# A change to a kernel

A Trainium2 kernel in Tile for eight cores. Each change is traced through the code before it is run; then its result is given, and at the end why.

## The inputs

From the reference program:

~~~python
kernel_name = 'mk_xattn_seq_d1_seqx_r2_03d48e'
~~~

The reference program's inputs, by name, type and shape, before any split over the cores:

~~~text
x: bfloat16 [4, 1024, 1024]
ctx_2048: bfloat16 [4, 1601, 1024]
mask_Bx1xSxS2_ff0: bfloat16 [4, 1, 1024, 1601]
L0_xattn_Wq: bfloat16 [1024, 1024]
L0_xattn_bq: bfloat16 [1024]
L0_xattn_Wk: bfloat16 [1024, 256]
L0_xattn_bk: bfloat16 [256]
L0_xattn_Wv: bfloat16 [1024, 256]
L0_xattn_bv: bfloat16 [256]
L0_xattn_Wo: bfloat16 [1024, 1024]
L0_xattn_bo: bfloat16 [1024]
L0_xattn_gamma: bfloat16 [1024]
L0_xattn_beta: bfloat16 [1024]
~~~

## The kernel

This version passes the check below. Parts that the changes do not touch are left out, as marked.

~~~python
from contextlib import ExitStack
from concourse import bass, mybir
from concourse.libnrt import PhysicalAddress, logical_to_physical_core_id
from concourse.kernels.custom_comms.mesh import tile_mesh_allgather_device
from concourse.masks import make_identity
from concourse.replica_groups import get_dma_mask_from_physical
F32 = mybir.dt.float32
BF16 = mybir.dt.bfloat16
AF = mybir.ActivationFunctionType
ALU = mybir.AluOpType
P = 128
S = 1601
NS = 13
H = 1024
LB = 4
EPS = 1e-6
NARMS = 128
PB = 22
PB2 = 17
SCALE = 32 ** -0.5
# ... lines 21 to 28 left out
def rows(s):
    return min(P, S - s * P)
def kernel(tc, ins, outs):
# ... lines 32 to 35 left out
    wq, wk, wv, wo = (ins["L0_xattn_W" + c] for c in "qkvo")
    bq, bk, bv, bo = (ins["L0_xattn_b" + c] for c in "qkvo")
# ... lines 38 to 41 left out
    with outer:
        const = outer.enter_context(tc.sbuf_pool(name="const", bufs=1))
        late = outer.enter_context(ExitStack())
        ec = es.enter_context
        outer.push(es)
        two = ec(tc.sbuf_pool(name="two", bufs=2))
        four = ec(tc.sbuf_pool(name="four", bufs=4))
        pp = ec(tc.sbuf_pool(name="pp", bufs=PB))
        ps_s = ec(tc.psum_pool(name="ps_s", bufs=3))
        ps_m = ec(tc.psum_pool(name="ps_m", bufs=1))
        x_sb = const.tile([P, LB, H], BF16, name="x_sb")
        wqp = const.tile([P, 2, 8, 4, P], BF16, name="wqp")
        wk_sb = const.tile([P, 8, 256], BF16, name="wk_sb")
        wv_sb = const.tile([P, 8, 256], BF16, name="wv_sb")
        brow = const.tile([10, P], BF16, name="brow")
        bvb = const.tile([P, 256], BF16, name="bvb")
        ctxT = const.tile([P, 8, NS * P], BF16, name="ctxT")
        KT = const.tile([P, 2, NS * P], BF16, name="KT")
# ... lines 60 to 74 stand in the diff
        pp2 = early.enter_context(tc.sbuf_pool(name="pp2", bufs=PB2, side="right"))
        ps2 = ExitStack()
        outer.push(ps2)
        ps_x = [ps2.enter_context(tc.psum_pool(name="ps_x", bufs=1))]
        x_r = x.rearrange("(b p) h -> p b h", p=P)
# ... lines 80 to 82 left out
        wo_r = wo[:, :].rearrange("(k p) n -> p k n", p=P)
# ... lines 84 to 87 left out
        def load_ctx(s):
            t = pp2.tile([P, H], BF16, name="q")
            ctx_nat[s] = t
            n = rows(s)
            ld(out=t[:n, :], in_=ctx[s * P : s * P + n, :])
        def load_mask(lb):
            t = two.tile([P, S], BF16, name="maskn")
            mask_nat[lb] = t
            ld(out=t[:], in_=mask[lb * P : (lb + 1) * P, :])
        def load_x(lb):
            ld(out=x_sb[:, lb, :], in_=x_r[:, lb, :])
        def load_wq(c, i):
            t = pp2.tile([P, H], BF16, name="q")
# ... lines 101 to 117 left out
        ld(out=bvb[:], in_=bv[None, :].to_broadcast([P, 256]))
# ... lines 119 to 121 left out
        load_x(1)
        for i in range(4):
            load_wq(1, i)
        nc.vector.memset(warm[:], 0.0)
        make_identity(nc, ident[:])
# ... lines 127 to 132 stand in the diff
        onat = {}
        flip = [0]
        now = [-1]
        def misc(shape, dt):
            flip[0] ^= 1
            pool = ps_x[0] if ps_x and flip[0] else ps_m
            return pool.tile(shape, dt, name="m")
        def chunks(n, cost, fn):
            return [(cost, lambda i=i: fn(i)) for i in range(n)]
        def warmup(n):
            t = ps_s.tile([P, 2, 512], F32, name="s")
            for i in range(n):
                nc.tensor.matmul(t[:, i % 2, :], warm[:, 0:P], warm[:], start=True, stop=True)
        def bias_item():
            t = misc([P, 10], BF16)
            nc.tensor.transpose(t[:], brow[:], ident[:10, :10])
            nc.vector.tensor_copy(biasc[:], t[:])
        def xt_item(lb, op=nc.vector.tensor_copy):
            def f(i):
                t = misc([P, 8, P], BF16)
                for k in range(8):
                    nc.tensor.transpose(t[:, k, :], x_sb[:, lb, k * P : (k + 1) * P], ident[:])
                xT[lb] = four.tile([P, 8, P], BF16, name="xT")
                op(xT[lb][:], t[:])
            return chunks(1, 1024, f)
        def ct_item(s, op=nc.vector.tensor_copy):
            def f(i):
                n = rows(s)
                t = misc([P, 8, P], BF16)
                src = ctx_nat.pop(s)
                for k in range(8):
                    nc.tensor.transpose(t[:, k, :n], src[:n, k * P : (k + 1) * P], ident[:n, :n])
                op(ctxT[:, :, s * P : s * P + n], t[:, :, :n])
            return chunks(1, 1024, f)
        def q_item(lb, c):
            st = {}
            def f(i):
                if i == 0:
                    st["t"] = misc([P, 4, P], F32)
                t = st["t"]
                for k in (2 * i, 2 * i + 1):
                    for g in range(4):
                        nc.tensor.matmul(t[:, g, :], wqp[:, c, k, g, :], xT[lb][:, k, :], start=(g == 0 and k == 0), stop=(g == 3 and k == 7))
                if i == 3:
                    q = two.tile([P, 4, P], BF16, name="QT", bufs=3)
                    QT[lb, c] = q
                    nc.vector.tensor_tensor(q[:], t[:], biasc[:, 4 * c : 4 * c + 4, None].to_broadcast([P, 4, P]), ALU.add)
            return chunks(4, 1024, f)
        def qg_item(lb, c, g):
            def f(i):
                t = misc([P, P], F32)
                for k in range(8):
                    nc.tensor.matmul(t[:], wqp[:, c, k, g, :], xT[lb][:, k, :], start=k == 0, stop=k == 7)
                if g == 0:
                    QT[lb, c] = two.tile([P, 4, P], BF16, name="QT", bufs=3)
                nc.vector.tensor_scalar(QT[lb, c][:, g, :], t[:], biasc[:, 4 * c + g : 4 * c + g + 1], None, ALU.add)
            return chunks(1, 1024, f)
        def k_item(ss, c):
            st = {}
            def f(i):
                if i == 0:
                    st["t"] = misc([P, 4, P], F32)
                t = st["t"]
                s = ss[i]
                n = rows(s)
                for k in range(8):
                    nc.tensor.matmul(t[:, i, :n], wk_sb[:, k, c * P : (c + 1) * P], ctxT[:, k, s * P : s * P + n], start=(i == 0 and k == 0), stop=(i == len(ss) - 1 and k == 7))
                if i == len(ss) - 1:
                    w = sum(rows(a) for a in ss)
                    nc.vector.tensor_scalar(KT[:, c, ss[0] * P : ss[0] * P + w], t[:].rearrange("p a b -> p (a b)")[:, 0:w], biasc[:, 8 + c : 9 + c], None, ALU.add)
            return chunks(len(ss), 1024, f)
        v_done = {}
        def v_item(ss, c):
            st = {}
            def f(i):
                if i == 0:
                    st["t"] = misc([P, 4, P], F32)
                t = st["t"]
                s = ss[i]
                n = rows(s)
                for k in range(8):
                    nc.tensor.matmul(t[:n, i, :], ctxT[:, k, s * P : s * P + n], wv_sb[:, k, c * P : (c + 1) * P], start=(i == 0 and k == 0), stop=(i == len(ss) - 1 and k == 7))
                if i == len(ss) - 1:
                    m = len(ss)
                    nc.vector.tensor_tensor(
                        V[:n, ss[0] : ss[0] + m, 4 * c : 4 * c + 4, 0:32],
                        t[:n, 0:m, :].rearrange("p a (h d) -> p a h d", h=4),
                        bvb[:n, None, c * P : (c + 1) * P].to_broadcast([n, m, P]).rearrange("p a (h d) -> p a h d", h=4),
                        ALU.add,
                    )
                    v_done.update({(x, c): now[0] for x in ss})
            return chunks(len(ss), 1024, f)
        def m_item(lb, half):
            def f(i):
                if half == 0:
                    emT[lb] = four.tile([P, NS, P], BF16, name="emT")
                ss = list(range(0, 8)) if half == 0 else list(range(8, NS))
                t = misc([P, 8, P], BF16)
                for i, s in enumerate(ss):
                    n = rows(s)
                    nc.tensor.transpose(t[:n, i, :], mask_nat[lb][:, s * P : s * P + n], ident[:])
                if half == 0:
                    nc.scalar.activation(emT[lb][:, 0:8, :], t[:], AF.Exp)
                else:
                    nc.scalar.activation(emT[lb][:, 8:12, :], t[:, 0:4, :], AF.Exp)
                    nc.scalar.activation(emT[lb][:65, 12, :], t[:65, 4, :], AF.Exp)
            return chunks(1, 1024 if half == 0 else 640, f)
        def mask_range(lb, i):
            hf, kind = divmod(i, 3)
            m = mask_nat[lb][:, hf * 801 : min(S, hf * 801 + 801)]
            d = two.tile([P, 801], BF16, name="mscr", bufs=1)[:, 0 : min(801, S - hf * 801)]
            acc = mcnt[:, kind, lb, hf : hf + 1]
            if kind == 0:
                nc.vector.tensor_scalar(d, m, MASK_LO, 0.0, ALU.is_lt, ALU.add, accum_out=acc)
            elif kind == 1:
                nc.vector.tensor_scalar(d, m, MASK_OFF, 0.0, ALU.is_le, ALU.add, accum_out=acc)
            else:
                nc.vector.tensor_scalar(d, m, MASK_HI, 0.0, ALU.is_gt, ALU.add, accum_out=acc)
# ... lines 251 to 305 stand in the diff
        stt = {}
# ... lines 307 to 329 stand in the diff
        def op_item(lb, hf):
            st = {}
            cs = slice(hf * 512, hf * 512 + 512)
            def f(i):
                if i == 0:
                    st["t"] = misc([P, 512], F32)
                t = st["t"]
                for k in (2 * i, 2 * i + 1):
                    nc.tensor.matmul(t[:], oT[lb][:, k, :], L["wo"][:, k, cs], start=k == 0, stop=k == 7)
                if i == 3:
                    if hf == 0:
                        stt[lb] = two.tile([P, 2, 6], F32, name="stt")
# ... lines 342 to 373 stand in the diff
                sb = fe(tc.sbuf_pool(name="f_sb", bufs=2))
                psa = fe(tc.psum_pool(name="f_psa", bufs=4))
                psb = fe(tc.psum_pool(name="f_psb", bufs=2))
                fe(tc.manual_schedule())
                mine = nc.dram_tensor("f_mine", [LB * P, H], BF16)
                every = nc.dram_tensor("f_every", [8 * LB * P, H], BF16)
                for lb in range(LB):
                    mk = sb.tile([P, S], BF16, name="mk")
                    nc.sync.dma_start(out=mk[:], in_=mask[lb * P : (lb + 1) * P, :])
                    t = psa.tile([P, 8, P], BF16, name="pa")
                    for k in range(8):
                        nc.tensor.transpose(t[:, k, :], x_sb[:, lb, k * P : (k + 1) * P], ident[:])
                    xt = sb.tile([P, 8, P], BF16, name="xt")
                    nc.vector.tensor_copy(xt[:], t[:])
                    on = sb.tile([P, 32, 32], BF16, name="on")
                    for c in range(2):
# ... lines 390 to 394 left out
                        nc.vector.tensor_tensor(q[:], t[:], biasc[:, 4 * c : 4 * c + 4, None].to_broadcast([P, 4, P]), ALU.add)
                        for j in range(4):
                            for g in range(4):
                                r = slice(32 * j, 32 * j + 32)
                                sc = sb.tile([P, S], F32, name="sc")
                                for s0 in range(0, S, 512):
                                    n = min(512, S - s0)
                                    t = psa.tile([P, 512], F32, name="pa")
                                    nc.tensor.matmul(t[:, :n], q[r, g, :], KT[r, c, s0 : s0 + n], start=True, stop=True)
                                    nc.vector.scalar_tensor_tensor(sc[:, s0 : s0 + n], t[:, :n], SCALE, mk[:, s0 : s0 + n], ALU.mult, ALU.add)
                                top = sb.tile([P, 1], F32, name="top")
                                nc.vector.tensor_reduce(top[:], sc[:], mybir.AxisListType.X, ALU.max, negate=True)
                                pr = sb.tile([P, S], BF16, name="pr")
                                nc.scalar.activation(pr[:], sc[:], AF.Exp, bias=top[:])
                                pT = sb.tile([P, NS, P], BF16, name="pT")
                                for ss in (range(0, 8), range(8, NS)):
                                    t = psa.tile([P, 8, P], BF16, name="pa")
                                    for i, s in enumerate(ss):
                                        n = rows(s)
                                        nc.tensor.transpose(t[:n, i, :], pr[:, s * P : s * P + n], ident[:])
                                        nc.vector.tensor_copy(pT[:n, s, :], t[:n, i, :])
                                a = psb.tile([P, 33], F32, name="pb")
                                for s in range(NS):
                                    n = rows(s)
                                    nc.tensor.matmul(a[:], pT[:n, s, :], V[:n, s, 4 * c + j, 0:33], start=s == 0, stop=s == NS - 1)
                                rz = sb.tile([P, 1], F32, name="rz")
                                nc.vector.reciprocal(rz[:], a[:, 32:33])
                                nc.vector.tensor_scalar(on[:, 16 * c + 4 * j + g, :], a[:, 0:32], rz[:], None, ALU.mult)
                    t = psa.tile([P, 8, P], BF16, name="pa")
                    for k in range(8):
                        nc.tensor.transpose(t[:, k, :], on[:].rearrange("p h d -> p (h d)")[:, k * P : (k + 1) * P], ident[:])
                    ot = sb.tile([P, 8, P], BF16, name="ot")
                    nc.vector.tensor_copy(ot[:], t[:])
                    y = sb.tile([P, H], F32, name="y")
                    st = sb.tile([P, 2, 6], F32, name="st")
                    nc.vector.tensor_tensor(y[:], x_sb[:, lb, :], L["bo"][:], ALU.add)
                    for hf in range(2):
                        cs = slice(hf * 512, hf * 512 + 512)
                        t = psa.tile([P, 512], F32, name="pa")
                        for k in range(8):
                            nc.tensor.matmul(t[:], ot[:, k, :], L["wo"][:, k, cs], start=k == 0, stop=k == 7)
                        nc.vector.tensor_tensor(y[:, cs], t[:], y[:, cs], ALU.add)
                        nc.vector.bn_stats(st[:, hf, :], y[:, cs])
                    mv = sb.tile([P, 2], F32, name="mv")
                    nc.vector.bn_aggr(mv[:], st[:].rearrange("p a b -> p (a b)"))
                    rs = sb.tile([P, 1], F32, name="rs")
                    nc.vector.tensor_scalar(rs[:], mv[:, 1:2], EPS, None, ALU.add)
                    nc.gpsimd.tensor_tensor(rs[:], rs[:], mhalf[:], ALU.pow)
                    nc.vector.scalar_tensor_tensor(y[:], y[:], mv[:, 0:1], L["ga"][:], ALU.subtract, ALU.mult)
                    ob = sb.tile([P, H], BF16, name="ob")
                    nc.vector.scalar_tensor_tensor(ob[:], y[:], rs[:, 0:1], L["be"][:], ALU.mult, ALU.add)
# ... lines 446 to 472 stand in the diff
            g.tensor_scalar(okm[:, n : 2 * n], z, RZ_HI, None, ALU.is_le)
            g.tensor_copy(okm[:, 2 * n : 2 * n + 4 * LB], mok[:].rearrange("p a b c -> p (a b c)"))
            ok = const.tile([P, 1], F32, name="ok")
            nc.vector.tensor_reduce(ok[:], okm[:], mybir.AxisListType.X, ALU.min)
            okb = const.tile([P, 1], BF16, name="okb")
            g.tensor_copy(okb[:], ok[:])
            t = ps_m.tile([1, 1], F32, name="m")
# ... lines 480 to 488 stand in the diff
            nc.gpsimd.tensor_scalar(bad[:], low[:], float(P), None, ALU.is_lt)
            return bad
        def run(item):
            for _, f in item:
                f()
        warmup(10)
        bias_item()
        run(ct_item(0))
        run(k_item([0], 0))
        run(xt_item(0))
        for k in range(8):
# ... lines 500 to 518 stand in the diff
                add(t, t + 1, qg_item(1, 0, (5, 6, 8, 9).index(t)))
            if t in (3, 7, 10):
                add(t, 99, v_item([(3, 7, 10).index(t)], 0))
        add(11, 12, m_item(1, 0))
        add(11, 13, m_item(1, 1))
        for ss in ((3, 4), (5, 6), (7, 8), (9, 10), (11,), (12,)):
            add(11, 99, v_item(ss, 0))
        add(16, 23, xt_item(2))
        add(17, 24, q_item(2, 0))
        add(22, 25, m_item(2, 0))
        add(22, 26, m_item(2, 1))
        quads = [(0, 1, 2, 3), (4, 5, 6, 7), (8, 9, 10, 11), (12,)]
        add(26, 40, k_item(quads[0], 1))
        add(27, 36, xt_item(3))
        add(27, 37, q_item(3, 0))
        add(27, 40, k_item(quads[1], 1))
        add(34, 38, m_item(3, 0))
        add(34, 39, m_item(3, 1))
        add(28, 45, k_item(quads[2], 1))
        add(28, 48, k_item(quads[3], 1))
        add(36, 50, q_item(0, 1))
# ... lines 540 to 561 stand in the diff
        for s in range(9, NS):
            at(s - 8, load_ctx, s)
        for i in range(6):
            at(12 + i, mask_range, 0, i)
        at(4, load_mask, 1)
        for i in range(8):
            at(14 + i, perm_wq, 1, i, nc.vector.tensor_copy)
        at(12, load_x, 2)
        at(12, load_x, 3)
        for i in range(6):
            at(21 + i, mask_range, 1, i)
        at(18, load_mask, 2)
        for i in range(6):
            at(31 + i, mask_range, 2, i)
        at(28, load_mask, 3)
# ... lines 577 to 590 stand in the diff
                if not av_pool:
                    ps2.close()
                    ps_x.clear()
                    av_pool.append(ec(tc.psum_pool(name="ps_a", bufs=1)))
                av_chunk(*av.pop(0))
                used += 264
                n -= 1
            while av7 and n > 0 and not work and av_ready(av7[0], t):
                av_chunk(*av7.pop(0))
                used += 264
                n -= 1
            return used
        def step_work(t, budget):
            now[0] = t
            for f, a in side.get(t, ()):
                f(*a)
            ended = 0
            if dveq:
                dveq.pop(0)()
            backlog = len(p_sb)
            left = budget - run_av(t, 2 if backlog < 18 else 3 if backlog < 26 else 4)
            while work:
                e, d, item, ready = work[0]
                late_ = any(w[1] <= t for w in work)
                if not late_ and (e > t or left < 512 or (ready and not ready()) or ended >= (3 if ps_x else 1)):
                    break
                c, f = item.pop(0)
                f()
                left -= c
                if not item:
                    work.pop(0)
                    ended += 1
            if left > 264:
                run_av(t, int(left // 264))
# ... lines 625 to 631 stand in the diff
                        av_chunk(*av.pop(0))
                else:
                    run(work.pop(0)[2])
        for t in range(NT):
# ... lines 636 to 639 left out
            if t > 0:
                mult(t - 1, 1)
            step_work(t, 2200)
            if t + 1 < NT:
# ... lines 644 to 689 stand in the diff
        unsafe = nc.values_load(bad[0:1, 0:1], min_val=0, max_val=1, skip_runtime_bounds_check_because="the comparison yields 0 or 1")
        with tc.If(unsafe != 0):
            true_max_path()
~~~

## The check

Each version is built for the chip and then run in the instruction-level simulator with its race detector on. The run must end, and the outputs must be finite and agree with the reference within bounds. A version can fail by a data race, a semaphore race, a deadlock, NaN or inf, wrong values, a read of memory that it has not written, or a refusal by the build. The simulator fills memory that was never written with NaN and refuses most reads of bytes that still belong to an earlier tile. Tile gives a tile its slot at its first write; tiles of one tag take their slots in the order in which the code first writes them, while other ready work may be reordered; a deadlock over slots is found when the kernel is built.

## Change 1, to the kernel above

~~~diff
--- before.py
+++ after.py
@@ -60,15 +60,18 @@
         V = const.tile([P, NS, 8, 34], BF16, name="V")
         biasc = const.tile([P, 10], F32, name="biasc")
         mhalf = const.tile([P, 1], F32, name="mhalf")
-        rzall = const.tile([P, LB, 32], F32, name="rzall")
+        epst = const.tile([P, 1], F32, name="epst")
+        rzall = const.tile([P, LB + 1, 32], F32, name="rzall")
         mok = const.tile([P, 2, LB, 2], F32, name="mok")
         mcnt = const.tile([P, 3, LB, 2], F32, name="mcnt")
         ones = const.tile([P, 1], BF16, name="ones")
         warm = const.tile([P, 512], BF16, name="warm")
         flags = const.tile([1, 8, 16], F32, name="flags")
         ident = const.tile([P, P], BF16, name="ident")
-        recv = [nc.dram_tensor(f"recv{lb}", [8, P, H], BF16) for lb in range(LB)]
-        cc = ec(tc.collective(replica_groups=[list(range(8))], shared_outs=[r[:] for r in recv] + [flags[:]], sems=LB + 1))
+        blocks = [(0, P), (P, P), (2 * P, P), (3 * P, 64), (3 * P + 64, 64)]
+        NB = len(blocks)
+        recv = [nc.dram_tensor(f"recv{i}", [8, n, H], BF16) for i, (_, n) in enumerate(blocks)]
+        cc = ec(tc.collective(replica_groups=[list(range(8))], shared_outs=[r[:] for r in recv] + [flags[:]], sems=NB + 7))
         ec(tc.manual_schedule())
         early = ExitStack()
         outer.push(early)
@@ -127,6 +130,8 @@
         nc.vector.memset(V[:, :, :, 32:33], 1.0)
         nc.vector.memset(mhalf[:], -0.5)
         nc.vector.memset(ones[:], 1.0)
+        nc.vector.memset(rzall[:], 1.0)
+        nc.vector.memset(epst[:], EPS)
         xT = {}
         QT = {}
         emT = {}
@@ -251,55 +256,83 @@
         def mask_ok():
             nc.vector.tensor_tensor(mok[:, 0], mcnt[:, 0], mcnt[:, 1], ALU.is_equal)
             nc.vector.tensor_scalar(mok[:, 1], mcnt[:, 2], 0.0, None, ALU.is_equal)
-        phases = [(0, 0), (1, 0), (2, 0), (3, 0), (0, 1), (1, 1), (2, 1), (3, 1)]
-        steps = [(lb, c, s) for lb, c in phases for s in range(NS)]
+        phases = [(0, 0, 0, P), (1, 0, 0, P), (2, 0, 0, P), (3, 0, 0, P), (0, 1, 0, P), (1, 1, 0, P), (2, 1, 0, P), (3, 1, 0, 64), (3, 1, 64, 64)]
+        steps = []
+        for ph, (lb, c, l0, nl) in enumerate(phases):
+            w = P // nl
+            for s0 in range(0, NS, w):
+                steps.append((ph, tuple(range(s0, min(NS, s0 + w)))))
         NT = len(steps)
+        first = [min(t for t in range(NT) if steps[t][0] == ph) for ph in range(len(phases))]
         s_ps = {}
         p_sb = {}
         def scores(t):
-            lb, c, s = steps[t]
-            n = rows(s)
+            ph, ss = steps[t]
+            lb, c, l0, nl = phases[ph]
             tl = [ps_s.tile([P, 2, 512], F32, name="s") for _ in range(2)]
-            for j in range(4):
-                r = slice(32 * j, 32 * j + 32)
-                nc.tensor.matmul(tl[j // 2][:n, j % 2, :], KT[r, c, s * P : s * P + n], QT[lb, c][r].rearrange("p g l -> p (g l)"), start=True, stop=True)
+            for i, s in enumerate(ss):
+                n = rows(s)
+                for j in range(4):
+                    r = slice(32 * j, 32 * j + 32)
+                    q = QT[lb, c][r, :, l0 : l0 + nl]
+                    o = tl[j // 2][:n, j % 2, i * 4 * nl : (i + 1) * 4 * nl]
+                    if nl == P:
+                        q = q.rearrange("p g l -> p (g l)")
+                    else:
+                        o = o.rearrange("p (g l) -> p g l", g=4)
+                    nc.tensor.matmul(o, KT[r, c, s * P : s * P + n], q, start=i == 0, stop=i == len(ss) - 1)
             s_ps[t] = tl
         def expo(t, h):
-            lb, c, s = steps[t]
-            n = rows(s)
+            ph, ss = steps[t]
+            nl = phases[ph][3]
+            n = rows(ss[0])
+            w = len(ss) * 4 * nl
             pool = pp2 if (t < NS and h == 1) else pp
-            p = pool.tile([P, 8, P], BF16, name="q" if pool is pp2 else "p")
+            p = pool.tile([P, 2, 512], BF16, name="q" if pool is pp2 else "p")
             p_sb[t, h] = p
-            nc.scalar.activation(p[:n].rearrange("p a l -> p (a l)"), s_ps[t][h][:n].rearrange("p a l -> p (a l)"), AF.Exp, scale=SCALE)
+            if w == 512:
+                nc.scalar.activation(p[:n].rearrange("p a l -> p (a l)"), s_ps[t][h][:n].rearrange("p a l -> p (a l)"), AF.Exp, scale=SCALE)
+            else:
+                nc.scalar.activation(p[:n, :, 0:w], s_ps[t][h][:n, :, 0:w], AF.Exp, scale=SCALE)
         def on_pool(t, h):
-            return h == 1 and t < NT - 6 and (t < 13 or t % 2 == 1)
+            return h == 1 and t < NT - 8 and (t < 13 or t % 2 == 1)
         def mult(t, h):
-            lb, c, s = steps[t]
-            n = rows(s)
+            ph, ss = steps[t]
+            lb, c, l0, nl = phases[ph]
             p = p_sb[t, h]
             eng = nc.gpsimd if on_pool(t, h) else nc.vector
-            eng.tensor_tensor(p[:n], p[:n], emT[lb][:n, s, None, :].to_broadcast([n, 8, P]), ALU.mult)
+            n = rows(ss[0])
+            if nl == P:
+                v = p[:n].rearrange("p a (g l) -> p (a g) l", l=P)
+                eng.tensor_tensor(v, v, emT[lb][:n, ss[0], None, :].to_broadcast([n, 8, P]), ALU.mult)
+            else:
+                for i, s in enumerate(ss):
+                    v = p[:n, :, i * 256 : i * 256 + 256].rearrange("p a (g l) -> p a g l", g=4)
+                    eng.tensor_tensor(v, v, emT[lb][:n, s, None, None, l0 : l0 + nl].to_broadcast([n, 2, 4, nl]), ALU.mult)
         av_ps = {}
         av_done = {}
-        def av_chunk(ph, h, s):
-            lb, c = phases[ph]
-            t = ph * NS + s
-            n = rows(s)
-            if s == 0:
-                pool = ps_m if (ph == 7 and h == 1) else av_pool[0]
+        def av_chunk(ph, h, t):
+            lb, c, l0, nl = phases[ph]
+            ss = steps[t][1]
+            if t == first[ph]:
+                pool = ps_m if (ph == 8 and h == 1) else av_pool[0]
                 av_ps[ph, h] = pool.tile([P, 8, 33], F32, name="m")
             a = av_ps[ph, h]
             p = p_sb.pop((t, h))
-            for i in range(8):
-                kv = 4 * c + 2 * h + i // 4
-                nc.tensor.matmul(a[:, i, :], p[:n, i, :], V[:n, s, kv, 0:33], start=(s == 0 and i == 0), stop=(s == NS - 1 and i == 7))
-            if s == NS - 1:
-                if lb not in onat:
-                    onat[lb] = four.tile([P, 32, 32], BF16, name="onat")
+            for si, s in enumerate(ss):
+                n = rows(s)
+                for i in range(8):
+                    kv = 4 * c + 2 * h + i // 4
+                    o = si * 4 * nl + (i % 4) * nl
+                    nc.tensor.matmul(a[:nl, i, :], p[:n, i // 4, o : o + nl], V[:n, s, kv, 0:33], start=(s == 0 and i == 0), stop=(s == NS - 1 and i == 7))
+            if ss[-1] == NS - 1:
+                key = lb if nl == P or c == 0 else (lb, l0)
+                if key not in onat:
+                    onat[key] = four.tile([P, 32, 32], BF16, name="onat") if nl == P else L["two"].tile([64, 32, 32], BF16, name="onh")
                 h0 = 16 * c + 8 * h
-                rz = rzall[:, lb, h0 : h0 + 8, None]
-                nc.vector.reciprocal(rz, a[:, :, 32:33])
-                nc.vector.tensor_tensor(onat[lb][:, h0 : h0 + 8, :], a[:, :, 0:32], rz.to_broadcast([P, 8, 32]), ALU.mult)
+                rz = rzall[:nl, lb + (l0 > 0), h0 : h0 + 8, None]
+                nc.vector.reciprocal(rz, a[:nl, :, 32:33])
+                nc.vector.tensor_tensor(onat[key][:, h0 : h0 + 8, :], a[:nl, :, 0:32], rz.to_broadcast([nl, 8, 32]), ALU.mult)
                 av_done[ph, h] = now[0]
         oT = {}
         yt = {}
@@ -307,23 +340,24 @@
         L = {}
         def open_late():
             early.close()
-            lp = late.enter_context(tc.sbuf_pool(name="late", bufs=1, side="right"))
+            L["one"] = lp = late.enter_context(tc.sbuf_pool(name="late", bufs=1, side="right"))
             L["two"] = late.enter_context(tc.sbuf_pool(name="late2", bufs=2, side="right"))
             for nm, shape in (("wo", [P, 8, H]), ("bo", [P, H]), ("ga", [P, H]), ("be", [P, H])):
                 L[nm] = lp.tile(shape, BF16, name="l_" + nm)
             ld(out=L["wo"][:], in_=wo_r)
             for nm, src in (("bo", bo), ("ga", gamma), ("be", beta)):
                 ld(out=L[nm][:], in_=src[None, :].to_broadcast([P, H]))
-        def ot_part(lb, k0, k1, pool, op):
-            if lb not in oT:
-                oT[lb] = L["two"].tile([P, 8, P], BF16, name="oT")
+        def ot_part(key, k0, k1, pool, op):
+            n = 64 if isinstance(key, tuple) else P
+            if key not in oT:
+                oT[key] = L["two"].tile([P, 8, P], BF16, name="oT", bufs=3)
             t = pool()
-            o = onat[lb][:].rearrange("p h d -> p (h d)")
+            o = onat[key][:].rearrange("p h d -> p (h d)")
             for k in range(k0, k1):
-                nc.tensor.transpose(t[:, k - k0, :], o[:, k * P : (k + 1) * P], ident[:])
-            op(oT[lb][:, k0:k1, :], t[:, 0 : k1 - k0, :])
-        def ot_item(lb, k0, k1):
-            return chunks(1, 128 * (k1 - k0), lambda i: ot_part(lb, k0, k1, lambda: misc([P, 8, P], BF16), nc.vector.tensor_copy))
+                nc.tensor.transpose(t[:, k - k0, :n], o[:, k * P : (k + 1) * P], ident[:n, :n])
+            op(oT[key][:, k0:k1, :n], t[:, 0 : k1 - k0, :n])
+        def ot_item(key, k0, k1):
+            return chunks(1, 128 * (k1 - k0), lambda i: ot_part(key, k0, k1, lambda: misc([P, 8, P], BF16), nc.vector.tensor_copy))
         def xb_pre(lb):
             yt[lb] = two.tile([P, H], F32, name="yt", bufs=1)
             nc.gpsimd.tensor_tensor(yt[lb][:], x_sb[:, lb, :], L["bo"][:], ALU.add)
@@ -342,32 +376,103 @@
                     nc.vector.tensor_tensor(yt[lb][:, cs], t[:], yt[lb][:, cs], ALU.add)
                     nc.vector.bn_stats(stt[lb][:, hf, :], yt[lb][:, cs])
                     if hf == 1:
-                        finish(lb)
+                        finish(lb, lb, P)
             return chunks(4, 1024, f)
-        def moments(lb):
+        yc = {}
+        def pre_item(hf):
+            lb = LB - 1
+            st = {}
+            cs = slice(hf * 512, hf * 512 + 512)
+            def f(i):
+                if i == 0:
+                    st["t"] = misc([P, 512], F32)
+                t = st["t"]
+                if i == 0:
+                    nc.tensor.matmul(t[:], ident[:], x_sb[:, lb, cs], start=True, stop=False)
+                    nc.tensor.matmul(t[:], ident[:], L["bo"][:, cs], start=False, stop=False)
+                else:
+                    for k in (2 * i - 2, 2 * i - 1):
+                        nc.tensor.matmul(t[:], oT[lb][:, k, :], L["wo"][:, k, cs], start=False, stop=k == 3)
+                if i == 2:
+                    if hf == 0:
+                        yc["hi"] = L["one"].tile([P, H], BF16, name="ychi")
+                        yc["lo"] = L["one"].tile([P, H], BF16, name="yclo")
+                    nc.vector.tensor_copy(yc["hi"][:, cs], t[:])
+                    nc.vector.tensor_tensor(yc["lo"][:, cs], t[:], yc["hi"][:, cs], ALU.subtract)
+            return chunks(3, 1024, f)
+        def yc_add(o, l0, hf):
+            cs = slice(hf * 512, hf * 512 + 512)
+            nc.tensor.matmul(o, ident[:, l0 : l0 + 64], yc["hi"][:, cs], start=True, stop=False)
+            nc.tensor.matmul(o, ident[:, l0 : l0 + 64], yc["lo"][:, cs], start=False, stop=False)
+        def oph_item(l0, hf):
+            key = (LB - 1, l0)
+            st = {}
+            cs = slice(hf * 512, hf * 512 + 512)
+            def f(i):
+                if i == 0:
+                    st["t"] = misc([P, 512], F32)
+                    yc_add(st["t"][:64], l0, hf)
+                    return
+                t = st["t"]
+                for k in (2 * i + 2, 2 * i + 3):
+                    nc.tensor.matmul(t[:64], oT[key][:, k, 0:64], L["wo"][:, k, cs], start=False, stop=k == 7)
+                if i == 2:
+                    if hf == 0:
+                        stt[key] = two.tile([P, 2, 6], F32, name="stt")
+                        yt[key] = two.tile([P, H], F32, name="yt", bufs=1)
+                    nc.vector.tensor_copy(yt[key][:64, cs], t[:64])
+                    nc.vector.bn_stats(stt[key][:64, hf, :], yt[key][:64, cs])
+                    if hf == 1:
+                        finish(key, LB - 1, 64)
+            return chunks(3, 1024, f)
+        def moments(key, n):
             mv = two.tile([P, 2], F32, name="mv")
-            nc.vector.bn_aggr(mv[:], stt[lb][:].rearrange("p a b -> p (a b)"))
+            nc.vector.bn_aggr(mv[:n], stt[key][:n].rearrange("p a b -> p (a b)"))
             ve = two.tile([P, 1], F32, name="ve")
-            nc.vector.tensor_scalar(ve[:], mv[:, 1:2], EPS, None, ALU.add)
+            nc.vector.tensor_scalar(ve[:n], mv[:n, 1:2], EPS, None, ALU.add)
             rs = two.tile([P, 1], F32, name="rs")
-            nc.gpsimd.tensor_tensor(rs[:], ve[:], mhalf[:], ALU.pow)
+            nc.gpsimd.tensor_tensor(rs[:n], ve[:n], mhalf[:n], ALU.pow)
             return mv, rs
         dveq = []
-        def finish(lb):
-            y = yt[lb]
+        def finish(key, blk, n):
+            y = yt[key]
             ob = L["two"].tile([P, H], BF16, name="ob")
             st = {}
             def mom():
-                st["m"] = moments(lb)
+                st["m"] = moments(key, n)
             def center(cs):
-                nc.vector.scalar_tensor_tensor(y[:, cs], y[:, cs], st["m"][0][:, 0:1], L["ga"][:, cs], ALU.subtract, ALU.mult)
+                nc.vector.scalar_tensor_tensor(y[:n, cs], y[:n, cs], st["m"][0][:n, 0:1], L["ga"][:n, cs], ALU.subtract, ALU.mult)
             def shift(cs):
-                nc.vector.scalar_tensor_tensor(ob[:, cs], y[:, cs], st["m"][1][:, 0:1], L["be"][:, cs], ALU.mult, ALU.add)
+                nc.vector.scalar_tensor_tensor(ob[:n, cs], y[:n, cs], st["m"][1][:n, 0:1], L["be"][:n, cs], ALU.mult, ALU.add)
             dveq.append(mom)
             for f in (center, shift):
                 for cs in (slice(0, 512), slice(512, 1024)):
                     dveq.append(lambda f=f, cs=cs: f(cs))
-            dveq.append(lambda: gather(lb, ob))
+            dveq.append(lambda: gather(blk, ob))
+        def gather(blk, ob):
+            r0, n = blocks[blk]
+            last = blk == NB - 1
+            for arm in tc.SwitchCoreId([mybir.EngineType.Pool, mybir.EngineType.SP], n=NARMS):
+                rank = arm.logical % 8
+                first_id = arm.logical - rank
+                phys = [logical_to_physical_core_id(first_id + r, arm.node_id_4, trn_type="TRN2") for r in range(8)]
+                masks = [get_dma_mask_from_physical(phys[r], phys[0]) for r in range(8)]
+                if rank == 0:
+                    nc.sync.dma_start(out=out[0, r0 : r0 + n, :], in_=ob[:n])
+                    if blk == 0:
+                        cc.wait_entry_barrier(synchronizes=[recv[blk][:]])
+                    if not last:
+                        total = sum(bin(m).count("1") for m in masks[1:])
+                        cc.wait_inc(cc.sems[blk], total, acquire=[recv[blk][:]])
+                    for r in range(1, 8):
+                        if last:
+                            cc.wait_inc(cc.sems[blk + r - 1], bin(masks[r]).count("1"), acquire=[recv[blk][r]])
+                        b = (r % 2) * 512 + r0
+                        nc.sync.dma_start(out=out[r // 2, b : b + n, :], in_=recv[blk][r])
+                else:
+                    to = PhysicalAddress.from_phys(phys[0])
+                    sem = cc.sems[blk + rank - 1 if last else blk]
+                    cc.remote_dma(recv[blk][rank], ob[:n], remote_sem=sem, pid=to.pnc, routing_id=to.rid, dma_engine_mask=masks[rank])
         def true_max_path():
             with ExitStack() as fs:
                 fe = fs.enter_context
@@ -446,27 +551,9 @@
                     nc.sync.dma_start(out=mine[lb * P : (lb + 1) * P, :], in_=ob[:])
                 tile_mesh_allgather_device(tc, every[:], mine[:], replica_groups=[list(range(8))])
                 nc.sync.dma_start(out=out[:, :, :].rearrange("b l h -> (b l) h"), in_=every[:])
-        def gather(lb, ob):
-            nc.sync.dma_start(out=out[0, lb * P : (lb + 1) * P, :], in_=ob[:])
-            got = cc.sems[lb]
-            for arm in tc.SwitchCoreId([mybir.EngineType.Pool, mybir.EngineType.SP], n=NARMS):
-                rank = arm.logical % 8
-                first = arm.logical - rank
-                phys = [logical_to_physical_core_id(first + r, arm.node_id_4, trn_type="TRN2") for r in range(8)]
-                masks = [get_dma_mask_from_physical(phys[r], phys[0]) for r in range(8)]
-                if rank == 0:
-                    if lb == 0:
-                        cc.wait_entry_barrier(synchronizes=[recv[lb][:]])
-                    total = sum(bin(m).count("1") for m in masks[1:])
-                    cc.wait_inc(got, total, acquire=[recv[lb][:]])
-                    for r in range(1, 8):
-                        nc.sync.dma_start(out=out[r // 2, (r % 2) * 512 + lb * P : (r % 2) * 512 + (lb + 1) * P, :], in_=recv[lb][r])
-                else:
-                    to = PhysicalAddress.from_phys(phys[0])
-                    cc.remote_dma(recv[lb][rank], ob[:], remote_sem=got, pid=to.pnc, routing_id=to.rid, dma_engine_mask=masks[rank])
         def send_flag():
             z = rzall[:].rearrange("p a h -> p (a h)")
-            n = LB * 32
+            n = (LB + 1) * 32
             okm = two.tile([P, 2 * n + 4 * LB], F32, name="yt", bufs=1)
             g = nc.gpsimd
             g.tensor_scalar(okm[:, 0:n], z, RZ_LO, None, ALU.is_ge)
@@ -480,9 +567,9 @@
             nc.tensor.matmul(t[:], okb[:], ones[:], start=True, stop=True)
             mine = const.tile([1, 16], F32, name="mine")
             nc.scalar.copy(mine[:], t[:].to_broadcast([1, 16]))
-            cc.remote_dma_broadcast_einops(flags[:], mine[:], remote_sem=cc.sems[LB], repeat="R p f -> S p R f")
+            cc.remote_dma_broadcast_einops(flags[:], mine[:], remote_sem=cc.sems[NB + 6], repeat="R p f -> S p R f")
         def recv_flag():
-            cc.wait_inc(cc.sems[LB], 16, acquire=[flags[:]])
+            cc.wait_inc(cc.sems[NB + 6], 16, acquire=[flags[:]])
             low = const.tile([1, 1], F32, name="low")
             nc.vector.tensor_reduce(low[:], flags[:, :, 0], mybir.AxisListType.X, ALU.min)
             bad = const.tile([1, 1], mybir.dt.int32, name="bad")
@@ -500,19 +587,16 @@
             perm_wq(0, k, nc.vector.tensor_copy if k % 2 == 0 else nc.scalar.copy)
         run(q_item(0, 0))
         scores(0)
-        run(ct_item(1))
-        run(k_item([1], 0))
-        run(m_item(0, 0))
-        run(ct_item(2))
         work = []
         def add(e, d, item, ready=None):
             work.append([e, d, item, ready])
+        add(0, 0, ct_item(1))
+        add(0, 0, k_item([1], 0))
+        add(0, 0, ct_item(2))
         for t in range(11):
             add(t, t, k_item([t + 2], 0))
             if t + 3 < NS:
                 add(t, t, ct_item(t + 3))
-            if t == 0:
-                add(0, 0, m_item(0, 1))
             if t == 4:
                 add(t, t + 1, xt_item(1))
             if t in (5, 6, 8, 9):
@@ -540,22 +624,30 @@
         for q4 in quads:
             add(36, 62, v_item(q4, 1))
         add(54, 63, q_item(1, 1))
-        for lb in range(3):
-            r = lambda lb=lb: av_done.get((4 + lb, 1), 999) < now[0]
-            if lb < 2:
-                add(60 + 13 * lb, 76 + 13 * lb, q_item(2 + lb, 1))
-            add(65 + 13 * lb, 999, ot_item(lb, 0, 8), r)
-            add(65 + 13 * lb, 999, op_item(lb, 0), r)
-            add(65 + 13 * lb, 999, op_item(lb, 1), r)
-        add(80, 999, ot_item(3, 0, 4))
+        def done(ph):
+            return lambda: av_done.get((ph, 1), 999) < now[0]
+        add(60, 76, q_item(2, 1))
+        add(65, 999, ot_item(0, 0, 8), done(4))
+        add(65, 999, op_item(0, 0), done(4))
+        add(65, 999, op_item(0, 1), done(4))
+        add(73, 89, q_item(3, 1))
+        add(74, 999, ot_item(3, 0, 4))
+        add(74, 999, pre_item(0))
+        add(74, 999, pre_item(1))
+        for ph, lb in ((5, 1), (6, 2)):
+            add(first[ph + 1], 999, ot_item(lb, 0, 8), done(ph))
+            add(first[ph + 1], 999, op_item(lb, 0), done(ph))
+            add(first[ph + 1], 999, op_item(lb, 1), done(ph))
+        add(first[8], 999, ot_item((3, 0), 4, 8), done(7))
+        add(first[8], 999, oph_item(0, 0), done(7))
+        add(first[8], 999, oph_item(0, 1), done(7))
         av = []
-        for ph in range(7):
+        av7 = []
+        for ph in range(9):
             for h in range(2):
-                for s in range(NS):
-                    av.append((ph, h, s))
-        for s in range(NS):
-            av.append((7, 0, s))
-        av7 = [(7, 1, s) for s in range(NS)]
+                for t in range(NT):
+                    if steps[t][0] == ph:
+                        (av7 if (ph, h) == (8, 1) else av).append((ph, h, t))
         side = {}
         def at(t, f, *a):
             side.setdefault(t, []).append((f, a))
@@ -577,14 +669,18 @@
         for i in range(6):
             at(44 + i, mask_range, 3, i)
         at(51, mask_ok)
-        for lb in range(3):
-            at(63 + 13 * lb, xb_pre, lb)
+        for t, lb in ((63, 0), (77, 1), (90, 2)):
+            at(t, xb_pre, lb)
         av_pool = []
         AV_START = 12
+        def v_ok(a, t):
+            return v_done.get((steps[a[2]][1][-1], phases[a[0]][1]), 999) < t
         def av_ready(a, t):
-            ph, h, s = a
-            lag = 4 if on_pool(ph * NS + s, h) else 3
-            return t >= AV_START and ph * NS + s + lag <= t and v_done.get((s, phases[ph][1]), 999) < t and (s > 0 or max(av_done.values(), default=-1) < t)
+            ph, h, ta = a
+            lag = 4 if on_pool(ta, h) else 3
+            if t >= NT - 6:
+                lag = 2
+            return t >= AV_START and ta + lag <= t and v_ok(a, t) and (ta != first[ph] or (ph == 8 and h == 1) or max(av_done.values(), default=-1) < t)
         def run_av(t, n):
             used = 0
             while av and n > 0 and av_ready(av[0], t):
@@ -625,7 +721,7 @@
         def p_room(t, h):
             cap = PB - 1
             while sum(1 for k in p_sb if not (k[0] < NS and k[1] == 1)) >= cap and not (t < NS and h == 1):
-                if av and (av[0][2], phases[av[0][0]][1]) in v_done:
+                if av and v_ok(av[0], 998):
                     if not av_pool:
                         run_av(t, 1)
                     else:
@@ -644,46 +740,58 @@
                 scores(t + 1)
             p_room(t, 1)
             expo(t, 1)
+            if t == 0:
+                run(m_item(0, 0))
+                run(m_item(0, 1))
             mult(t, 0)
         mult(NT - 1, 1)
         lb = LB - 1
+        key = (lb, 64)
         while work:
             run(work.pop(0)[2])
         while dveq:
             dveq.pop(0)()
+        sq = two.tile([P, 1], F32, name="sq")
+        nc.scalar.activation(sq[:], epst[:], AF.Sqrt)
+        yp = ps_s.tile([P, 2, 512], F32, name="s")
+        for hf in range(2):
+            yc_add(yp[:64, hf, :], 64, hf)
         while av:
             av_chunk(*av.pop(0))
-        yp = ps_s.tile([P, 2, 512], F32, name="s")
-        for hf in range(2):
-            cs = slice(hf * 512, hf * 512 + 512)
-            nc.tensor.matmul(yp[:, hf, :], ident[:], x_sb[:, lb, cs], start=True, stop=False)
-            nc.tensor.matmul(yp[:, hf, :], ident[:], L["bo"][:, cs], start=False, stop=False)
-            for k in range(4):
-                nc.tensor.matmul(yp[:, hf, :], oT[lb][:, k, :], L["wo"][:, k, cs], start=False, stop=False)
         while av7:
             av_chunk(*av7.pop(0))
         fresh = lambda: ps_s.tile([P, 8, P], BF16, name="s")
-        ot_part(lb, 4, 6, fresh, nc.scalar.copy)
-        for hf in range(2):
-            for k in (4, 5):
-                nc.tensor.matmul(yp[:, hf, :], oT[lb][:, k, :], L["wo"][:, k, hf * 512 : hf * 512 + 512], start=False, stop=False)
-        ot_part(lb, 6, 8, fresh, nc.scalar.copy)
-        stt[lb] = two.tile([P, 2, 6], F32, name="stt")
-        for hf in range(2):
-            for k in (6, 7):
-                nc.tensor.matmul(yp[:, hf, :], oT[lb][:, k, :], L["wo"][:, k, hf * 512 : hf * 512 + 512], start=False, stop=k == 7)
-            nc.vector.bn_stats(stt[lb][:, hf, :], yp[:, hf, :])
-        mv, rs = moments(lb)
+        stt[key] = two.tile([P, 2, 6], F32, name="stt")
+        for k0 in (4, 6):
+            ot_part(key, k0, k0 + 2, fresh, nc.scalar.copy)
+            for hf in range(2):
+                for k in (k0, k0 + 1):
+                    nc.tensor.matmul(yp[:64, hf, :], oT[key][:, k, 0:64], L["wo"][:, k, hf * 512 : hf * 512 + 512], start=False, stop=k == 7)
+                if k0 == 6:
+                    nc.vector.bn_stats(stt[key][:64, hf, :], yp[:64, hf, :])
+        mv = two.tile([P, 2], F32, name="mv")
+        nc.vector.bn_aggr(mv[:64], stt[key][:64].rearrange("p a b -> p (a b)"))
+        sd = two.tile([P, 1], F32, name="sd")
+        nc.scalar.activation(sd[:64], mv[:64, 1:2], AF.Sqrt, bias=epst[:64])
+        rs = two.tile([P, 1], F32, name="rs")
+        nc.vector.reciprocal(rs[:64], sd[:64])
+        nm = two.tile([P, 1], F32, name="nm")
+        nc.vector.scalar_tensor_tensor(nm[:64], mv[:64, 0:1], -1.0, rs[:64], ALU.mult, ALU.mult)
         ob = L["two"].tile([P, H], BF16, name="ob")
-        nm = two.tile([P, 1], F32, name="nm")
-        nc.vector.scalar_tensor_tensor(nm[:], mv[:, 0:1], -1.0, rs[:], ALU.mult, ALU.mult)
-        nn = two.tile([P, H], F32, name="yt", bufs=1)
-        nc.scalar.activation(nn[:, 512:1024], yp[:, 1, :], AF.Identity, scale=rs[:, 0:1], bias=nm[:, 0:1])
-        nc.vector.scalar_tensor_tensor(nn[:, 0:512], yp[:, 0, :], mv[:, 0:1], L["ga"][:, 0:512], ALU.subtract, ALU.mult)
-        nc.vector.scalar_tensor_tensor(ob[:, 0:512], nn[:, 0:512], rs[:, 0:1], L["be"][:, 0:512], ALU.mult, ALU.add)
-        nc.vector.tensor_tensor(nn[:, 512:1024], nn[:, 512:1024], L["ga"][:, 512:1024], ALU.mult)
-        nc.vector.tensor_tensor(ob[:, 512:1024], nn[:, 512:1024], L["be"][:, 512:1024], ALU.add)
-        gather(lb, ob)
+        nn = L["two"].tile([P, H], BF16, name="oT", bufs=3)
+        y = two.tile([P, H], F32, name="yt", bufs=1)
+        A, B, C = slice(0, 448), slice(448, 768), slice(768, 1024)
+        yf = yp[:64].rearrange("p a b -> p (a b)")
+        nc.scalar.activation(nn[:64, C], yf[:, C], AF.Identity, scale=rs[:64, 0:1], bias=nm[:64, 0:1])
+        nc.scalar.activation(nn[:64, 512:768], yf[:, 512:768], AF.Identity, scale=rs[:64, 0:1], bias=nm[:64, 0:1])
+        nc.scalar.activation(nn[:64, 448:512], yf[:, 448:512], AF.Identity, scale=rs[:64, 0:1], bias=nm[:64, 0:1])
+        nc.gpsimd.tensor_tensor(nn[:64, C], nn[:64, C], L["ga"][:64, C], ALU.mult)
+        nc.gpsimd.tensor_tensor(ob[:64, C], nn[:64, C], L["be"][:64, C], ALU.add)
+        nc.vector.scalar_tensor_tensor(y[:64, A], yf[:, A], mv[:64, 0:1], L["ga"][:64, A], ALU.subtract, ALU.mult)
+        nc.vector.scalar_tensor_tensor(ob[:64, A], y[:64, A], rs[:64, 0:1], L["be"][:64, A], ALU.mult, ALU.add)
+        nc.vector.tensor_tensor(nn[:64, B], nn[:64, B], L["ga"][:64, B], ALU.mult)
+        nc.vector.tensor_tensor(ob[:64, B], nn[:64, B], L["be"][:64, B], ALU.add)
+        gather(NB - 1, ob)
         send_flag()
         bad = recv_flag()
         es.close()
~~~

### Trace

1. The diff, in order.
 - Tiles and semaphores: `epst` is new, `rzall` gains a row, `recv` has five blocks, and `sems=NB + 7` gives 12.
 - Memsets of `rzall` and `epst`.
 - Phases: (3,1) is split into two halves of 64 queries; `scores`, `expo`, `mult` and `av_chunk` take tuples of context blocks.
 - `open_late`/`ot_part`: tag `oT` gets `bufs=3`; tags `ychi`, `yclo`, `onh` are new.
 - `pre_item`, `yc_add`, `oph_item` are new; `finish` and `moments` take a row count.
 - `gather` moves, with one semaphore per rank for the last block; the flag uses `sems[NB + 6]`.
 - Work list, side times, `av_ready` and the tail change.

2. Step count. Seven full phases give 91 steps. Each half phase pairs blocks (0,1)…(10,11),(12,), so 7 steps. NT=105, `first[7]`=91, `first[8]`=98.

3. Does the paired score layout break a PSUM group? Each j owns one bank of `tl[j // 2]`. Block i=0 writes columns 0–255 with `start`; i=1 writes 256–511 without it. The Trainium skill's PSUM page says the start clears the bank's bits for the written quadrants, and a later write onto clear bits overwrites. Pairs have 128 rows each; block 12 stands alone with 65 rows. Both halves come out right.

4. Index check. `p[:, a, i*256 + g*64 + l]` holds what `av_chunk` reads at `o = si*4*nl + (i % 4)*nl` with a = i // 4. `mult` broadcasts `emT` to [128,2,4,64], matching. `a[:nl]` starts once per group and tile, in one bank. Closed.

5. Who writes `rzall` row 4? The memset covers everything with 1.0; phase 8 writes partitions 0–63 at heads 16–31. The RZ constants are left out; a rejection would select the slower exact path.

6. Heads and rows. `onh` gets heads 16–31, and `ot_part` reads k=4..7, exactly those columns. `yc_add` with `ident[:, 64:128]` moves rows 64–127 of `yc` to partitions 0–63. hi plus lo keeps the precision. The order of `oT` tiles is 0, 3, 1, 2, (3,0), (3,64), nn; each third predecessor has been consumed.

7. Semaphores. The last block uses indices 4..10, the flag 11, out of 12. Blocks 0–3 have one each. Every rank's wait names its own mask count and `recv[blk][r]`. No two meanings share a semaphore.

8. SBUF after `open_late`, bytes per partition: const about 76,900; `two` about 15,800; `four` 29,696; `pp` 45,056; late 26,624; late2 6,144+4,096+4,096=14,336. That is about 208,400 against about 208 KiB (the Trainium skill's SBUF page). It fits, as far as printed tiles go.

9. Tag `yt` has `bufs=1` in `two`. `xb_pre(lb)` writes it on GpSimd; the last reader is the second `shift`, a VectorE instruction queued through `dveq`, one entry per step. New: `oph_item` does `yt[key] = two.tile([P, H], F32, name="yt", bufs=1)` followed by `nc.vector.tensor_copy(yt[key][:64, cs], t[:64])`. Is block 2's last shift issued before this copy on VectorE?

10. When does block 2 finish? Phase 6 covers steps 78–90. `(6,0,90)` has lag 3, so t=93, and the 13 chunks of `(6,1)` follow it. A budget of 2200 at 264 allows 8 chunks a step, so 14 chunks need t=93 and 94. `done(6)` holds from 95. With `ps_x` empty at most one item ends per step: `ot_item(2)` at 95; `op_item(2,0)`, two 1024-cost chunks a step, at 96 and 97; `op_item(2,1)` at 98 and 99. `finish(2)` therefore queues six entries at t=99 at the earliest: mom at 100, center at 101 and 102, shift at 103 and 104. The second shift is traced at t=104.

11. When does the copy come? Phase 7 covers 91–97. From t=99 the lag is 2, so `(7,0,97)` runs at 99. At t=100, backlog is about 12, so n=2; then `left`=1672 allows six more, and the seven `(7,1)` chunks finish. `done(7)` holds at 101. `ot_item((3,0),4,8)` runs at 101, `oph_item(0,0)` chunks 0 and 1 at 102, chunk 2 at 103. The copy into `yt[(3,0)]` is traced at 103, before the second shift of block 2 at 104.

12. Could it fall the other way? If block 2 finishes at 100 or later, its second shift does not pop inside the loop (last t=104). The tail runs `while work: run(...)` before `while dveq`, so the remaining `oph_item` copies would still precede the shift. Only a finish at 99 with `done(7)` a step later than step 11 found would place the copy after it.

13. Consequence. The new tile waits for the slot of `yt[2]`, released only after the shift. Both instructions are VectorE's, and the copy stands ahead under `tc.manual_schedule()`. The skill calls VectorE's queue strict FIFO, so the copy would wait for an instruction behind it. The older inversion, `xb_pre` ahead of a shift, crosses engines: GpSimd waits while VectorE goes on, so it does not close a cycle. If the scheduler may pull the shift forward, the cycle vanishes; that is the doubt.

14. Remaining tail. `yp` is held with `ps_s` at three two-bank slots, leaving two for `fresh`. ScalarE and VectorE readers of `yp` bank 0 are serialized by Tile. `nn` and `ob` on GpSimd are in SBUF. `epst` is set early. The tail's `y` in tag `yt` comes after the `dveq` flush. These close.

15. Weighing: the arithmetic, layout, semaphores and space close. The one standing fault is the same-engine wait on the single `yt` slot, which a build with ordered instructions would report as a deadlock. It rests on a schedule count with a one-step margin, so the forecast is a deadlock with moderate confidence.

Verdict before the run: it deadlocks (chance of passing: 42 in 100).

### Result

The version deadlocked.

~~~text
concourse.bass_interp.DeadlockException: Deadlock detected!
Tile m_5168 (needed by I-5169, InstMatmult from kernel.py::405) is waiting for a slot of tag 'm' (without tag= or offset=, a tile's tag is its name) of pool 'ps_m' (bufs=1); all of that tag's slots are held by m_5122.
Tile yt_5161 (needed by I-5162, InstTensorCopy from kernel.py::423) is waiting for a slot of tag 'yt' (without tag= or offset=, a tile's tag is its name) of pool 'two' (bufs=1); all of that tag's slots are held by yt_4162.
If the tiles on a line above must be live at the same time, raise bufs= for their tag or give some of them another tag.
Core 0, ins I-5163, InstBNStats from kernel.py::424 deadlocked waiting for instruction I-5162, InstTensorCopy from kernel.py::423 to complete in instruction I-5163
Core 0, ins I-5166, InstTensorTensor from kernel.py::311 deadlocked waiting for instruction I-5163, InstBNStats from kernel.py::424 to start in instruction I-5166
Core 0, ins I-5167, InstTensorTensor from kernel.py::311 deadlocked waiting for instruction I-5166, InstTensorTensor from kernel.py::311 to start in instruction I-5167
Core 0, ins I-5170, InstMatmult from kernel.py::406 deadlocked waiting for instruction I-5169, InstMatmult from kernel.py::405 to start in instruction I-5170
Core 0, ins I-5171, InstMatmult from kernel.py::418 deadlocked waiting for instruction I-5170, InstMatmult from kernel.py::406 to start in instruction I-5171
Core 0, ins I-5172, InstMatmult from kernel.py::418 deadlocked waiting for instruction I-5171, InstMatmult from kernel.py::418 to start in instruction I-5172
Core 0, ins I-5173, InstMatmult from kernel.py::418 deadlocked waiting for instruction I-5172, InstMatmult from kernel.py::418 to start in instruction I-5173
Core 0, ins I-5175, InstTensorCopy from kernel.py::423 deadlocked waiting for instruction I-5174, InstMatmult from kernel.py::418 to complete in instruction I-5175
[cut]
~~~

## Trying a fix

Steps 9 to 13 found it. I-5162, the `tensor_copy` of `oph_item(0, 0)`, needs `yt_5161` while block 2's `yt_4162` holds the only slot; m_5122 waits for that copy, so m_5168 waits too. Block 2's queued shifts must be traced before the copy; draining `dveq` there costs no space.

~~~diff
--- before.py
+++ after.py
@@ -419,4 +419,6 @@
                 if i == 2:
                     if hf == 0:
+                        while dveq:
+                            dveq.pop(0)()
                         stt[key] = two.tile([P, 2, 6], F32, name="stt")
                         yt[key] = two.tile([P, H], F32, name="yt", bufs=1)
~~~

The work list runs in order, so `finish(2)` has filled `dveq` before `oph_item(0, 0)` reaches its copy. The drain puts both shifts ahead of it on VectorE, and their `pow` on GpSimd needs nothing later. No tile is added. The gather of block 2 only moves earlier. What remains is a second fault that the deadlock hid, such as a race in the last block's arms or a value error in the split phase. Chance of passing: 77 in 100.

The patched version passed the check.

The pass bears out the cause; the patched version was not run on a chip. It cures the fault: the shift that frees the slot is now traced before the copy. "Both shifts" is loose: at t=104 the first is already traced, so the drain adds the second and block 2's gather. A second `yt` slot would also serve; by step 8's total 4,096 bytes just fit, untested.

## Why change 1 failed

Under `tc.manual_schedule()`, an instruction cannot wait for a slot that an instruction written later on its own engine frees. The rule follows from in-order VectorE issue under `tc.manual_schedule()`, and the run bears it out. Before the change no VectorE copy took this tag: `xb_pre` took it on GpSimd for blocks 0 to 2, and the tail's `nn` came only after `dveq` was emptied.

On a chip. The build stops while the instructions are being ordered, so no program exists and nothing reaches a chip.

The trace in hindsight. Steps 9 and 13 decided it, and the fault they name is right, but the schedule is off.
Step 10, "14 chunks need t=93 and 94", is false: the first (6,1) chunk needs `max(av_done.values(), default=-1) < t`, and (6,0) ends at 93, so (6,1) starts at 94 and ends at 95. `done(6)` holds from 96, `finish(2)` runs at 100, the first shift is traced at 104, and the second is left for the tail.
Step 11, "the seven `(7,1)` chunks finish" at 100, is false: two run there and five at 101, because `op_item(2,1)` uses the rest of step 100. `done(7)` holds from 102 and the copy is at 104, not 103.
Step 12's branch, a finish at 100 or later, is what happened. The result settles step 13's doubt: the shift was not pulled forward. Step 5 left the RZ constants open; the pass of the patched version does not show which path ran.

To carry over. When a change adds a new writer to a `bufs=1` tag whose last reader is deferred through a queue such as `dveq`, check for each step and for the tail that the reader is traced before that writer on the same engine, including the order in which the tail empties its queues. A writer on another engine may be traced ahead of the reader, as `xb_pre` was, unless the reader waits in turn for something behind that writer, such as the `pow` on GpSimd.
